# A change to a kernel

A Trainium2 kernel in raw Bass. Each change is traced through the code before it is run; then its result is given, and at the end why.

## The inputs

The reference program's inputs, by name, type and shape:

~~~text
x: float32 [8, 64, 64, 192]
L0_conv_W_in: float32 [768, 192]
L0_conv_conv_w: float32 [384, 1, 3, 3]
L0_conv_conv_b: float32 [384]
L0_conv_x_proj_weight: float32 [2, 70, 384]
L0_conv_A_logs: float32 [12]
L0_conv_Ds: float32 [12]
L0_conv_dt_bias: float32 [12]
L0_conv_init_states: float32 [12, 64, 32]
L0_conv_W_out: float32 [192, 384]
L0_conv_W1: float32 [768, 192]
L0_conv_b1: float32 [768]
L0_conv_W2: float32 [192, 768]
L0_conv_b2: float32 [192]
L1_conv_bn1_g: float32 [96]
L1_conv_bn1_b: float32 [96]
L1_conv_bn1_m: float32 [96]
L1_conv_bn1_v: float32 [96]
L1_conv_bn2_g: float32 [96]
L1_conv_bn2_b: float32 [96]
L1_conv_bn2_m: float32 [96]
L1_conv_bn2_v: float32 [96]
L1_conv_bn3_g: float32 [96]
L1_conv_bn3_b: float32 [96]
L1_conv_bn3_m: float32 [96]
L1_conv_bn3_v: float32 [96]
L1_conv_conv1_w: float32 [3, 3, 96, 96]
L1_conv_conv1_b: float32 [96]
L1_conv_conv2_w: float32 [3, 3, 96, 96]
L1_conv_conv2_b: float32 [96]
L1_conv_conv3_w: float32 [1, 1, 96, 96]
L1_conv_conv3_b: float32 [96]
L1_conv_ln_g: float32 [96]
L1_conv_ln_b: float32 [96]
L1_conv_in_proj_w: float32 [384, 96]
L1_conv_conv2d_w: float32 [3, 3, 1, 192]
L1_conv_conv2d_b: float32 [192]
L1_conv_x_proj_w: float32 [4, 38, 192]
L1_conv_dt_proj_w: float32 [4, 192, 6]
L1_conv_dt_proj_b: float32 [4, 192]
L1_conv_A_logs: float32 [4, 192, 16]
L1_conv_Ds: float32 [4, 192]
L1_conv_out_norm_g: float32 [192]
L1_conv_out_norm_b: float32 [192]
L1_conv_out_proj_w: float32 [96, 192]
~~~

## The kernel

This version passes the check below. Parts that the changes do not touch are left out, as marked.

~~~python
from contextlib import ExitStack
import numpy as np
import concourse.bass as bass
from concourse import mybir
F32 = mybir.dt.float32
BF = mybir.dt.bfloat16
ALU = mybir.AluOpType
ACT = mybir.ActivationFunctionType
L = 4096
PADW = 66
PADN = PADW * PADW
MUL, ADD, SUB, MAX = ALU.mult, ALU.add, ALU.subtract, ALU.max
# ... lines 13 to 29 left out
UNITS = [(k, c, d, g) for k in range(4) for c in (range(4) if k < 2 else range(3, -1, -1))
         for d in range(6) for g in range(4)]
NU = len(UNITS)
LAG = 3
NA, NH, NHC, NBR, NPT = 5, 3, 3, 2, 2
NP = 3
AHEAD = 3
W_SSD, W_F, W_CHAIN = 0.7, 1.0, 0.5
def parts(name, i):
    if name in ("a.load", "a.side", "b.fetch", "b.store", "c.load", "e.load", "e.norm", "g.load", "h.load"):
        return [0.0]
# ... lines 41 to 51 stand in the diff
        "e.inproj": [0.9] * 4, "e.side": [0.0], "e.conv": [0.86] * NTAP + [None], "e.silu": [0.0],
        "f.begin": [5 * W_CHAIN],
        "f.project": [1.7 * W_F] * 2 + [None] if i % 2 == 0 else [None],
        "f.steps": [0.9 * W_F] * 4 + [0.5 * W_F] * 2,
# ... lines 56 to 62 stand in the diff
        self.steps = []
    def step(self, name, i=0):
        for p, cost in enumerate(parts(name, i)):
# ... lines 66 to 68 left out
    def pipeline(self, n, *stages):
        for r in range(n + len(stages) - 1):
            for s in range(len(stages) - 1, -1, -1):
                if stages[s] and 0 <= r - s < n:
                    yield from self.step(stages[s], r - s)
    def woven(self, n, load, *stages):
        for r in range(n + len(stages)):
            left = [self.step(stages[s], r - s - 1) for s in range(len(stages) - 1, -1, -1)
                    if stages[s] and 0 <= r - s - 1 < n]
            while left:
                for g in list(left):
                    cost = next(g, None)
                    if cost is None:
                        left.remove(g)
                    else:
                        yield cost
            if load and r < n:
                yield from self.step(load, r)
# ... lines 87 to 93 stand in the diff
        yield from self.woven(8, "c.load", "c.gate", "c.outp", "c.mlp", "c.mlp2")
    def layer1(self):
        yield from self.step("d.begin")
        for i in range(8):
# ... lines 98 to 112 stand in the diff
    o = Order()
# ... lines 114 to 119 left out
    total = sum(rest())
    o.steps.clear()
    left, at = rest(), 0.0
    if scan:
        n = 0
        for u in range(NU + LAG + 1):
            for p in range(3):
                o.steps.append(("s", u, p))
                n += 1
                while at < total * n / 1155:
                    cost = next(left, None)
                    at = float("inf") if cost is None else at + cost
# ... lines 132 to 137 stand in the diff
        return [("a_xT", 2 * i + 1), ("a_xT", 2 * i + 2)]
    if name == "a.project":
# ... lines 140 to 147 stand in the diff
    if name == "b.setup" and p == 2:
# ... lines 149 to 157 left out
    if name == "c.outp":
# ... lines 159 to 166 stand in the diff
        return [("e_ipb", 1)]
    if name in ("e.mean", "g.mean") and p == 0:
# ... lines 169 to 175 left out
    if name == "f.project" and i % 2 == 0 and p < 2:
# ... lines 177 to 184 stand in the diff
    "rim": {"a": 1, "d": 1, "e": 1},
# ... lines 186 to 203 left out
DMAS = {"weights": None, "xt0": None, "xt1": None,
# ... lines 205 to 211 left out
        "xlo0": {"d": 48}, "xlo1": {"d": 48}, "xlo2": {"d": 32},
        "zo0": {"e": 128}, "zo1": {"e": 128},
        "xco": {"f": 32}, "xdo": {"f": 256},
        **{f"pp{j}": {"f": 16 * len(range(j, 32, 3))} for j in range(3)},
        **{f"dl{j}": {"f": 128} for j in range(4)},
        "bc0": {"s": 256}, "bc1": {"s": 256}, "pt0": {"s": 48 * 48}, "pt1": {"s": 48 * 48},
        **{f"de{j}": {"s": 16 * len(range(j, NU, NA))} for j in range(NA)},
        "ys0": {"s": 768}, "ys1": {"s": 768},
        "gy": {"g": 192}, "gy2": {"g": 768}, "gxc": {"g": 128},
        "hi0": {"h": 192}, "hi1": {"h": 192}, "ho0": {"h": 64}, "ho1": {"h": 64}}
class Round:
    def __init__(self, K, scan=None, fin=None, pre=None):
        self.K, self.scan, self.fin, self.pre = K, scan, fin, pre
        self.phases = (("g", "h") if fin else ()) + (tuple("abcdef") if pre else ()) + (("s",) if scan else ())
        self.steps = order_of(scan is not None, fin is not None, pre is not None)
        self.use, uses = {}, []
        for step in self.steps:
            for j, (name, n) in enumerate(emptied(*step)):
# ... lines 230 to 235 stand in the diff
            for f in self.phases:
                if f == phase:
                    break
                n += of.get(f, 0)
        return self.K.S[name], n
    def bank(self, step, j=0):
        return self.K.PB[self.use[step, j] % NP]
    def before(self, step, j=0):
# ... lines 244 to 247 left out
        return sum(of.get(f, 0) for f in self.phases)
class Memory:
    def __init__(self, t, size):
        self.t, self.size, self.at = t, size, 0
# ... lines 252 to 256 left out
class Tiles:
    def __init__(self, nc, A, ctx):
# ... lines 259 to 265 left out
        self.S = {n: ctx.enter_context(nc.semaphore(n)) for n in COMPUTE}
# ... lines 267 to 277 left out
        self.dld = dram("dld", (2, 4, 192, L))
# ... lines 279 to 295 left out
        self.M192 = sb("M192", [96, 96])
        self.ONE = sb("ONE", [128, 2])
# ... lines 298 to 304 left out
        self.H = sb("H", [128, NH, 1024])
# ... lines 306 to 308 left out
        self.CR = sb("CR", [128, 24])
        self.YS = sb("YS", [128, 2, 256])
        self.PU = ps("PU", [128, 2, 1024])
        self.PY = ps("PY", [128, 256])
        self.PB = [ps(f"PB{i}", [128, 512]) for i in range(NP)]
        T0 = self.T0 = sb("T0", [128, 3, 512])
        T1 = self.T1 = sb("T1", [128, 3, 512])
        XT = self.XT = sb("XT", [96, 2, 2, 512])
        XI = self.XI = sb("XI", [128, 2, 4, 192])
        B2 = self.B2 = sb("B2", [96, 2, 512])
        X2 = self.X2 = sb("X2", [96, 2, 512])
# ... lines 320 to 322 left out
        ra, rb = both()
# ... lines 324 to 328 left out
        self.TK0 = [rb(524) for _ in range(2)]
        self.PRK = rb(384)
        ra, rb = both()
# ... lines 332 to 342 left out
        ra, rb = both()
# ... lines 344 to 355 left out
        ra, rb = both()
# ... lines 357 to 360 left out
        ra, rb = both()
# ... lines 362 to 369 left out
        ra, rb = both()
        HW_ = 1024
        flat = [t[0:96].rearrange("p a n -> p (a n)")[:, 0:HW_] for t in (T0, T1, B2, X2)] + \
            [XT[:, i, :, :].rearrange("p a n -> p (a n)") for i in range(2)]
        bufs = flat + [ra(HW_, 96) for _ in range(2)]
        self.R0, self.E0 = bufs[0:4], bufs[4:8]
        self.PP = [t.bitcast(BF).rearrange("p (a n) -> p a n", a=3)
                   for t in (ra(3 * HW_ // 2, 96), ra(3 * HW_ // 2, 96), PX[0:96, 0:3 * HW_ // 2])]
        self.XD = [XI[:, i, :, :].rearrange("p a c -> p (a c)")[:, 0:512] for i in range(2)] + \
            [ra(512) for _ in range(6)]
        self.xpw = ra(512, 96).rearrange("p (m k c) -> p m k c", m=2, k=2)
        self.dtw = self.WD[:, :].rearrange("p (k c) -> p k c", k=2)
        ra, rb = both()
        self.XM = ra(2 * L, 96).rearrange("p (j l) -> p j l", j=2)
# ... lines 384 to 389 left out
    def vec(self, name, i=0, n=1, P=96):
        a = VCOL[name][0] + i
        return self.V[0:P, a:a + n]
# ... lines 393 to 399 left out
def strip(i):
    return slice(i * 512, (i + 1) * 512)
# ... lines 402 to 420 left out
    if phase not in R.phases:
# ... lines 422 to 430 left out
def tensor_round(K, R):
    pe, S, nc = K.nc.tensor, K.S, K.nc
    def bank(step, j=0):
        held = R.before(step, j)
        if held:
            pe.wait_ge(*held)
        return R.bank(step, j)
    def mm(out, w, x, start, stop):
        return nc.tensor.matmul(out, w, x, start=start, stop=stop, skip_group_check=True)
    def a_turn(i, p):
# ... lines 441 to 448 left out
    def a_project(i, j):
# ... lines 450 to 452 left out
        pb = bank(("a.project", i, j))
# ... lines 454 to 456 left out
    def a_conv(m, tap):
# ... lines 458 to 464 left out
        if tap < NTAP:
            pb = R.bank(("a.conv", m, 0))
# ... lines 467 to 482 stand in the diff
    def b_setup(_, p):
        if p == 1:
# ... lines 485 to 488 left out
            mm(p2[:, 0:384], K.ONES, K.S0, True, True).then_inc(S["b_pe"], 1)
# ... lines 490 to 495 left out
    def b_prepare(u, hf):
        c, k = divmod(u, 2)
        if hf == 0:
            tk, po = K.TK[u % 5], (0, 384)[k]
# ... lines 500 to 506 left out
        pb = bank(("b.prepare", u, hf), 1 - hf)
# ... lines 508 to 514 left out
        pb = bank(("b.mix", u, 0))
        pe.wait_ge(S["b_cb"], u + 1)
        mm(pb[:, 0:128], cc[:, 128:256], cc[:, 0:128], True, True).then_inc(S["b_g"], 1)
    def b_out(u, p):
        k = u % 2
        tk, po = K.TK[u % 5], (0, 384)[k]
# ... lines 521 to 538 left out
    def c_gate(i, p):
# ... lines 540 to 547 left out
        pb = bank(("c.gate", i, p))
# ... lines 549 to 559 left out
        pb = bank(("c.outp", i, m))
# ... lines 561 to 563 left out
    def c_mlp(i, j):
        xo = K.XO[i % 3]
        pe.wait_ge(S["c_xo"], 2 * i + 2)
        pb = bank(("c.mlp", i, j))
# ... lines 568 to 579 stand in the diff
    def d_conv1(i, tap):
# ... lines 581 to 610 left out
        pb = bank(("e.mean", i, 0))
# ... lines 612 to 614 left out
        pb = bank(("e.var", i, 0))
# ... lines 616 to 623 left out
        pb = bank(("e.inproj", i, e))
# ... lines 625 to 636 left out
        kk, v = divmod(p, 8)
# ... lines 638 to 642 left out
        pb = bank(("f.project", p, part))
# ... lines 644 to 647 left out
    def f_steps(p, part):
        kk, v = divmod(p, 8)
# ... lines 650 to 655 left out
        pb = bank(("f.steps", p, part))
# ... lines 657 to 682 left out
    def g_mean(i, p):
        if p == 0:
# ... lines 685 to 688 left out
            t.then_inc(S["mean"], 1)
    def g_var(i, p):
        pb = bank(("g.var", i, 0))
        pe.wait_ge(*R.at("sq", 2 * i + 2, "g"))
# ... lines 693 to 705 stand in the diff
            s1 = slice(512 + (q2 * 2 + q) * 128, 512 + (q2 * 2 + q + 1) * 128)
            mm(o, K.XT[:, i % 2, 0, s_], K.WP[:, 0:192], True, False)
            mm(o, K.XT[:, i % 2, 1, s_], K.WP[:, 192:384], False, False)
            mm(o, K.LB[i % 2][:, s_], K.PERM[:, 0:192], False, False)
# ... lines 710 to 722 stand in the diff
    ac, S = K.nc.scalar, K.S
# ... lines 724 to 727 left out
    ac.activation(K.DV0[:, 0:12], K.V[:, a0:a0 + 12], ACT.Exp).then_inc(S["b_act"], 1)
    ac.wait_ge(S["b_dve"], 3)
    ac.activation(K.DV0[0:96, 41:44], K.DV0[0:96, 38:41], ACT.Sqrt).then_inc(S["b_act"], 1)
def scalar_round(K, R):
    ac, S = K.nc.scalar, K.S
    def act(out, in_, f, **kw):
        return ac.activation(out, in_, f, **kw)
    def a_begin(_, p):
        take_over(ac, R, before_first(R))
    def a_turn(i, p):
# ... lines 738 to 745 left out
    def a_project(i, j):
# ... lines 747 to 753 left out
        act(rows8(o), tap_rows(img, i, 7), ACT.Identity, bias=bias, scale=K.WH[0:P, w + 7:w + 8])
        act(rows8(o8), tap_rows(img, i, 8), ACT.Copy, scale=K.WH[0:P, w + 8:w + 9]).then_inc(S["taps"], 1)
    def conv_tanh(ph, m, P):
        ac.wait_ge(*R.at("half", m + 1, ph))
        if m >= 3:
            ac.wait_ge(*R.at("silu", m - 2, ph))
        act(K.T0[0:P, m % 3, :], K.T1[0:P, m % 3, :], ACT.Tanh).then_inc(S["tanh"], 1)
# ... lines 761 to 765 left out
        side_taps("a", m, 128, K.XP[:, j], 9 * j, K.DV0[:, 15 + j:16 + j], i)
# ... lines 767 to 781 stand in the diff
        act(K.PRK[:, c * 12:c * 12 + 12].rearrange("p (k h) -> p k h", k=2),
            pb2[:, 0:140].rearrange("p (k c) -> p k c", k=2)[:, :, 64:70], ACT.Copy).then_inc(S["a_tk"], 1)
    def b_setup(_, p):
        if p == 0:
            take_over(ac, R, "a")
            act(K.S1, K.PRK, ACT.Abs).then_inc(S["b_act"], 1)
            ac.wait_ge(S["b_act"], 1)
            act(K.S1, K.S1, ACT.Exp, scale=-1.0).then_inc(S["b_act"], 1)
            ac.wait_ge(S["b_act"], 2)
            act(K.S1, K.S1, ACT.Ln, bias=K.ONE[:, 0:1]).then_inc(S["b_act"], 1)
# ... lines 792 to 797 left out
    def b_prepare(u, hf):
# ... lines 799 to 808 left out
    def c_begin(_, p):
        take_over(ac, R, "b")
    def c_gate(i, p):
# ... lines 812 to 820 left out
        pb = R.bank(("c.mlp", i, j))
# ... lines 822 to 828 left out
    def d_in(i, p):
# ... lines 830 to 832 left out
        act(K.YP[:, 0, 1 + 8 * i:9 + 8 * i, 1:65], rows8(K.XT[:, i % 2, 0, :]), ACT.Identity,
            bias=K.DV0[0:96, 35:36], scale=K.DV0[0:96, 32:33]).then_inc(S["d_in"], 1)
# ... lines 835 to 875 left out
    def e_inproj(i, e):
        pb = R.bank(("e.inproj", i, e))
# ... lines 878 to 881 left out
        if e < 2:
            act(K.YP[:, e, 1 + 8 * i:9 + 8 * i, 1:65], rows8(pb[0:96, :]), ACT.Identity,
                bias=K.IPW[:, e:e + 1]).then_inc(S["e_rows"], 1)
# ... lines 885 to 902 left out
    def f_project(p, part):
        kk, v = divmod(p, 8)
# ... lines 905 to 912 left out
        act(K.XD[i], R.bank(("f.project", p, part))[:, :], ACT.Copy).then_inc(S["f_xd"], 1)
    def f_steps(p, part):
        kk, v = divmod(p, 8)
        m = v % 2
        if part == 0 and p >= 2:
            ac.wait_ge(S["f_x2"], 2 * p - 2)
            for u in (2 * p, 2 * p + 1):
                ac.wait_ge(S[f"dl{u % 4}"], 16 * (u // 4))
        if part < 4:
            i, h = divmod(part, 2)
            u, o = 2 * p + h, strip(i)
            pb = R.bank(("f.steps", p, part))
            bias = K.vec("dtb1", (kk + 2 * h) * 2 + m)
            ac.wait_ge(S["f_dt"], 4 * p + part + 1)
            act(K.E0[u % 4][:, o], pb[0:96, :], ACT.Abs, bias=bias).then_inc(S["f_st"], 1)
            act(K.R0[u % 4][:, o], pb[0:96, :], ACT.Relu, bias=bias).then_inc(S["f_st"], 1)
        else:
            u = 2 * p + part - 4
            ac.wait_ge(S["f_st"], 2 * (4 * p + 2 + part - 4) + 1)
            act(K.E0[u % 4], K.E0[u % 4], ACT.Exp, scale=-1.0).then_inc(S["f_exp"], 1)
    def f_split(p, part):
        if part == 0:
            for u in (2 * p, 2 * p + 1):
                ac.wait_ge(S["f_exp"], u + 1)
                act(K.E0[u % 4], K.E0[u % 4], ACT.Ln, bias=K.ONE[0:96, 0:1]).then_inc(S["f_ln"], 1)
        elif part < 3:
            u = 2 * p + part - 1
            ac.wait_ge(S["f_sum"], 2 * u + 2)
            if u >= 3:
                ac.wait_ge(S[f"pp{u % 3}"], 16 * (u // 3))
            act(K.PP[u % 3][:, 0, :], K.E0[u % 4], ACT.Copy).then_inc(S["f_p0"], 1)
        elif part < 5:
            u = 2 * p + part - 3
            ac.wait_ge(S["f_x1"], u + 1)
            act(K.PP[u % 3][:, 1, :], K.E0[u % 4], ACT.Copy).then_inc(S["f_p1"], 1)
    def s_decay(u):
        k, c, d, g = UNITS[u]
        ai = k * 24 + d * 4 + g
        ac.wait_ge(S[f"de{u % NA}"], 16 * (u // NA + 1))
        act(K.dA[:, u % NA, :], K.dA[:, u % NA, :], ACT.Exp, scale=K.A1[:, ai:ai + 1]).then_inc(S["s_exp"], 1)
    def s_slot(u, p):
# ... lines 954 to 967 stand in the diff
                ac.wait_ge(S["s_sum"], w + 1)
                if v >= 2:
                    ac.wait_ge(S[f"ys{v % 2}"], 16 * (v // 2))
                act(K.YS[:, v % 2, :], K.PY[:, :], ACT.Copy).then_inc(S["s_y"], 1)
    def g_mean(i, p):
        if p == 1:
            ac.wait_ge(*R.at("xm", 2 * i + 2, "g"))
            if i >= 1:
                ac.wait_ge(*R.at("var", i, "g"))
            for j in range(2):
                act(K.T0[0:96, j, :], K.XM[:, j, strip(i)], ACT.Square).then_inc(S["sq"], 1)
    def g_var(i, p):
        ac.wait_ge(*R.at("var", i + 1, "g"))
        act(K.VR[:, strip(i)], R.bank(("g.var", i, 0))[0:96, :], ACT.Copy).then_inc(S["vr"], 1)
    def g_rstd(_, p):
        if p == 0:
            ac.wait_ge(*R.at("vr", 8, "g"))
            act(K.VR, K.VR, ACT.Ln, bias=K.ONE[0:96, 1:2]).then_inc(S["rstd"], 1)
        else:
            ac.wait_ge(*R.at("rstd", 1, "g"))
            act(K.VR, K.VR, ACT.Exp, scale=-0.5).then_inc(S["rstd"], 1)
    def h_gates(i, p):
        if p < 2:
            m = 2 * i + p
# ... lines 992 to 1013 stand in the diff
    v, S = K.nc.vector, K.S
# ... lines 1015 to 1032 left out
    d0, _ = K.col("ds0")
    v.tensor_tensor(DV0[:, 12:15], V[:, d0:d0 + 3], V[:, d0 + 3:d0 + 6], ADD)
    c0, _ = K.col("cb")
    v.tensor_scalar(DV0[:, 15:18], V[:, c0:c0 + 3], 0.5, None, MUL)
    c0, _ = K.col("b1")
# ... lines 1038 to 1041 left out
    c0, _ = K.col("cdb")
# ... lines 1043 to 1046 left out
    c0, _ = K.col("ds1")
# ... lines 1048 to 1062 left out
def vector_round(K, R):
    v, S, DV0 = K.nc.vector, K.S, K.DV0
    def tt(out, a, b, op):
        return v.tensor_tensor(out, a, b, op)
    def stt(out, a, s, b, op0, op1):
        return v.scalar_tensor_tensor(out, a, s, b, op0, op1)
# ... lines 1069 to 1092 left out
    def a_silu(m, p):
        if p:
            return
        i, j = divmod(m, 3)
        v.wait_ge(*R.at("tanh", m + 1, "a"))
        if i:
            v.wait_ge(S["a_tproj"], 4 * i)
            v.wait_ge(S[f"xj{j}"], 16 * i)
        stt(K.XJ[j], K.T0[:, m % 3, :], 1.0, K.T1[:, m % 3, :], ADD, MUL).then_inc(S["silu"], 1)
# ... lines 1102 to 1146 left out
        pb = R.bank(("b.mix", u, 0))
# ... lines 1148 to 1174 left out
    def c_begin(_, p):
        take_over(v, R, "b")
    def c_gate(i, p):
# ... lines 1178 to 1181 left out
        pb = R.bank(("c.gate", i, p))
# ... lines 1183 to 1186 left out
        else:
# ... lines 1188 to 1194 left out
            stt(K.YG[j], t0, 0.5, t1, MUL, MUL).then_inc(S["c_yr"], 1)
    def c_outp(i, m):
        v.wait_ge(S["c_out"], 2 * i + m + 1)
        if i >= 3:
            v.wait_ge(S["c_x1"], 2 * (i - 3) + 2)
        v.wait_ge(*R.at(f"xt{i % 2}", 16 * (i // 2 + 1), "c"))
        tt(K.XO[i % 3][:, strip(m)], R.bank(("c.outp", i, m))[0:96, :], K.XT[:, i % 2, m, :], ADD).then_inc(S["c_xo"], 1)
    def c_mlp(i, j):
        m = 6 * i + j
        v.wait_ge(S["c_hact"], m + 1)
        if i >= 2:
# ... lines 1206 to 1219 stand in the diff
        borders(K.YP, 2, 96)
    def e_begin(_, p):
        if p == 0:
            take_over(v, R, "d")
        else:
            v.wait_ge(*R.at("weights", 16, "e"))
            v.tensor_scalar(K.wig, K.wip, K.vec("lng"), None, MUL).then_inc(S["e_wg"], 1)
            borders(K.YP, 2, 96)
    def e_mean(i, p):
        v.wait_ge(*R.at("mean", i + 1, "e"))
        tt(K.XM1[:, strip(i)], K.XT[:, i % 2, 0, :], R.bank(("e.mean", i, 0))[0:96, :], SUB).then_inc(S["xm"], 1)
# ... lines 1231 to 1249 left out
    def e_silu(m, p):
# ... lines 1251 to 1254 left out
        stt(K.C1[:, j, strip(i)], K.T0[0:96, m % 3, :], 1.0, K.T1[0:96, m % 3, :], ADD, MUL).then_inc(S["silu"], 1)
    def f_begin(_, p):
        take_over(v, R, "e")
    def f_split(p, part):
        kk, v_ = divmod(p, 8)
        q4, m = divmod(v_, 2)
        if 1 <= part <= 2:
            h = part - 1
            u = 2 * p + h
            r, e = K.R0[u % 4], K.E0[u % 4]
            v.wait_ge(S["f_ln"], u + 1)
            v.wait_ge(S["f_st"], 2 * (4 * p + 2 + h) + 2)
            tt(r, r, e, ADD).then_inc(S["f_sum"], 1)
            v.wait_ge(S["f_sum"], 2 * u + 1)
            if kk == 0:
                tt(e, r, K.C1[:, m, q4 * 1024:(q4 + 1) * 1024], MUL).then_inc(S["f_sum"], 1)
            else:
                tt(e.rearrange("p (w h) -> p w h", h=64), r.rearrange("p (w h) -> p w h", h=64),
                   K.C1T[:, m, q4 * 16:(q4 + 1) * 16, :], MUL).then_inc(S["f_sum"], 1)
        elif 3 <= part <= 4:
            u = 2 * p + part - 3
            x = K.E0[u % 4]
            v.wait_ge(S["f_sum"], 2 * u + 2)
            v.wait_ge(S["f_p0"], u + 1)
            tt(x, x, K.PP[u % 3][:, 0, :], SUB).then_inc(S["f_x1"], 1)
    def s_slot(u, p):
        if p == 0 and 1 <= u <= NU:
            w = u - 1
            k, c, d, g = UNITS[w]
            gi = d * 4 + g
# ... lines 1285 to 1295 left out
            v.tensor_tensor_scan(h, a, x, 0.0 if first else K.CR[:, gi:gi + 1], MUL, ADD).then_inc(S["s_scan"], 1)
# ... lines 1297 to 1323 left out
    def h_gates(i, p):
        m = 2 * i + p
        if p < 2:
# ... lines 1327 to 1331 left out
            tt(K.XT[:, i % 2, p, :], K.XM[:, p, strip(i)], K.VR[:, strip(i)], MUL).then_inc(S["h_n"], 1)
        if p:
# ... lines 1334 to 1337 left out
            tt(o, o, K.ZB[i % 2][:, strip(j)], MUL).then_inc(S["h_gate"], 1)
    do = {"a.begin": a_begin, "a.conv": a_conv, "a.silu": a_silu, "b.setup": b_setup, "b.mix": b_mix, "b.out": b_out,
          "c.begin": c_begin, "c.gate": c_gate, "c.outp": c_outp, "c.mlp": c_mlp, "c.mlp2": c_mlp2,
# ... lines 1341 to 1347 stand in the diff
    po, S = K.nc.gpsimd, K.S
    def a_begin(_, p):
        take_over(po, R, before_first(R))
        for i in range(27):
            po.tensor_scalar(K.DG0[:, i, :], K.IDENT, K.WH[:, i:i + 1], 1.0, MUL, MUL).then_inc(S["diag"], 1)
    def side(ph, m, P):
        o = K.T1[0:P, m % 3, :]
        po.wait_ge(*R.at("taps", m + 1, ph))
        po.tensor_tensor(o, o, K.PX[0:P, strip(m % 3)], ADD).then_inc(S["side"], 1)
    def a_side(m, p):
        side("a", m, 128)
    def b_setup(_, p):
        if p == 0:
            take_over(po, R, "a")
    def b_prepare(u, hf):
# ... lines 1363 to 1365 left out
        tk, xo = K.TK[u % 5], (70, 0)[k]
# ... lines 1367 to 1375 left out
    def c_begin(_, p):
        take_over(po, R, "b")
    def c_gate(i, p):
# ... lines 1379 to 1394 left out
    def f_split(p, part):
        if 3 <= part <= 4:
            u = 2 * p + part - 3
            pp = K.PP[u % 3]
            po.wait_ge(S["f_p1"], u + 1)
            po.tensor_tensor(pp[:, 2, :], K.E0[u % 4], pp[:, 1, :], SUB).then_inc(S["f_x2"], 1)
    def s_slot(u, p):
        if p == 0 and 1 <= u <= NU:
            w = u - 1
            po.wait_ge(S["s_scan"], w + 1)
            if w >= NHC:
                po.wait_ge(S["s_sum"], w - NHC + 1)
            po.tensor_tensor(K.HC[:, w % NHC, :], K.H[:, w % NH, :], K.BR[:, (w // 24) % NBR, 1, :],
                             MUL).then_inc(S["s_mulC"], 1)
    def g_begin(_, p):
        if p:
            if p == 1:
                po.wait_ge(S["gy"], 192)
            s = slice((p - 1) * 1024, p * 1024)
            po.tensor_tensor(K.RB[0:96, s], K.RB[0:96, s], K.RA[0:96, s], ADD).then_inc(S["g_y13"], 1)
# ... lines 1415 to 1421 stand in the diff
    sp, S, A = K.nc.sync, K.S, K.A
# ... lines 1423 to 1431 left out
def sync_round(K, R):
    sp, S, A = K.nc.sync, K.S, K.A
    b, par = R.pre if R.pre else (None, None)
    fb, fp = R.fin if R.fin else (None, None)
    tkv = K.tkd.rearrange("(i p) c -> i p c", p=128)
# ... lines 1437 to 1443 left out
    def dma(out, in_, name):
        return sp.dma_start(out, in_).then_inc(S[name], 16)
    def a_begin(_, p):
# ... lines 1447 to 1449 left out
    def a_load(i, p):
        if i >= 2:
            sp.wait_ge(S["a_turn"], 2 * (i - 2) + 2)
        dma(K.XI[:, i % 2, :, :], xv[i], f"xin{i % 2}")
    def a_turn(i, p):
# ... lines 1455 to 1457 left out
    def a_silu(m, p):
        i, j = divmod(m, 3)
# ... lines 1460 to 1469 stand in the diff
            sp.wait_ge(S["b_dve"], 6)
# ... lines 1471 to 1501 left out
    def c_begin(_, p):
# ... lines 1503 to 1507 left out
    def c_load(i, p):
# ... lines 1509 to 1515 left out
        dma(K.Y1.rearrange("p (q c) -> p q c", q=4), yv[1, i], "y01")
# ... lines 1517 to 1523 stand in the diff
    def d_begin(_, p):
# ... lines 1525 to 1554 left out
    def f_project(p, part):
        kk, v = divmod(p, 8)
        if v % 2 == 0 and part:
            i = v + part - 1
            sp.wait_ge(S["f_xd"], 8 * kk + i + 1)
            dma(K.bcd[par, kk::2, :, strip(i)], K.XD[i][64:128, :], "xdo")
    def f_split(p, part):
        kk, v = divmod(p, 8)
        q4, m = divmod(v, 2)
        rows, cols = slice(m * 96, m * 96 + 96), slice(q4 * 1024, (q4 + 1) * 1024)
        if part in (2, 3):
            h = part - 2
            u = 2 * p + h
            sp.wait_ge(S["f_sum"], 2 * u + 1)
            dma(K.dld[par, kk + 2 * h, rows, cols], K.R0[u % 4], f"dl{u % 4}")
        if part in (4, 5):
            h = part - 4
            u = 2 * p + h
            sp.wait_ge(S["f_x2"], u + 1)
            dma(K.ptd[par, kk + 2 * h, :, rows, cols].rearrange("a c t -> c a t"), K.PP[u % 3], f"pp{u % 3}")
    def fetch_bc(n):
        k, c, _, _ = UNITS[24 * n]
# ... lines 1577 to 1583 left out
        k, c, d, _ = UNITS[4 * n]
# ... lines 1585 to 1597 left out
        k, c, d, _ = UNITS[4 * n]
# ... lines 1599 to 1636 left out
    def h_load(i, p):
        if i == 0:
            sp.wait_ge(S["g_all"], 40)
            sp.wait_ge(*R.at("mean", 8, "g"))
        if i >= 2:
            sp.wait_ge(S["h_gate"], 2 * (i - 2) + 2)
            sp.wait_ge(S["h_mm"], 2 * (i - 2) + 2)
# ... lines 1644 to 1659 stand in the diff
        if R.landed(name):
# ... lines 1661 to 1666 left out
def run_round(K, scan=None, fin=None, pre=None):
    R = Round(K, scan, fin, pre)
# ... lines 1669 to 1676 left out
        K = Tiles(nc, A, ctx)
# ... lines 1678 to 1681 left out
        run_round(K, pre=(0, 0))
        run_round(K, scan=(0, 0), pre=(1, 1))
# ... lines 1684 to 1688 left out
        run_round(K, scan=(NB - 1, 1), fin=(NB - 2, 0))
        run_round(K, fin=(NB - 1, 1))
# ... lines 1691 to 1693 left out
        x, _ = CCOL[name]
# ... lines 1695 to 1787 left out
~~~

## The check

Each version is built for the chip and then run in the instruction-level simulator with its race detector on. The run must end, and the outputs must be finite and agree with the reference within bounds. A version can fail by a data race, a semaphore race, a deadlock, NaN or inf, wrong values, a read of memory that it has not written, or a refusal by the build. The simulator fills memory that was never written with NaN and refuses most reads of bytes that still belong to an earlier tile.

## Change 1, to the kernel above

~~~diff
--- before.py
+++ after.py
@@ -41,11 +41,11 @@
     return {
         "a.begin": [2.0], "a.turn": [1.0, None], "a.project": [1.7] * 3,
         "a.conv": [0.86] * NTAP + [None],
-        "a.silu": [0.0] + ([1.8] * 4 + [None] if i % 3 == 2 else [None]),
+        "a.silu": [0.0, None], "a.tokens": [1.8] * 4 if i % 3 == 2 else [],
         "b.setup": [18 * W_CHAIN, 8 * W_CHAIN, 12 * W_CHAIN],
         "b.prepare": [0.7 * W_SSD] * 2, "b.mix": [0.5 * W_SSD], "b.out": [1.2 * W_SSD, 0.8 * W_SSD],
         "c.begin": [5 * W_CHAIN], "c.gate": [1.7, 0.5] * 3 + [None], "c.outp": [2.6] * 2,
-        "c.mlp": [1.7] * 6, "c.mlp2": [5.1] * 2 + [None],
+        "c.mlp": [1.7] * 6, "c.mlp2": [0.0] * 2 + [5.1] * 2 + [None],
         "d.begin": [5 * W_CHAIN], "d.in": [0.5],
         "d.conv1": [0.86] * 9 + [None], "d.conv2": [0.86] * 9 + [None], "d.conv3": [0.9, None],
         "e.begin": [5 * W_CHAIN, 1.0], "e.mean": [0.9], "e.var": [0.9], "e.rstd": [6 * W_CHAIN] * 2,
@@ -56,7 +56,7 @@
         "f.split": [0.5 * W_F] + [1.0 * W_F] * 2 + [0.5 * W_F] * 2 + [None],
         "g.begin": [25 * W_CHAIN] + [3 * W_CHAIN] * 8, "g.total": [1.0], "g.mean": [1.0] * 2,
         "g.var": [1.0], "g.rstd": [6 * W_CHAIN] * 2,
-        "h.gates": [1.0] * 2 + [None], "h.final": [3.2] * 2 + [None],
+        "h.gates": [1.0] * 2 + [None], "h.final": [0.0] * 2 + [3.2] * 2 + [None],
     }[name]
 class Order:
     def __init__(self):
@@ -87,7 +87,7 @@
     def layer0(self):
         yield from self.step("a.begin")
         yield from self.woven(8, "a.load", "a.turn", "a.project")
-        yield from self.pipeline(24, "a.side", None, "a.conv", "a.silu")
+        yield from self.pipeline(24, "a.side", "a.conv", None, "a.silu", "a.tokens")
         yield from self.step("b.setup")
         yield from self.woven(64, "b.fetch", None, "b.prepare", "b.mix", "b.out", "b.store")
         yield from self.step("c.begin")
@@ -98,15 +98,15 @@
             yield from self.step("d.in", i)
         yield from self.pipeline(8, "d.conv1", None, "d.conv2", "d.conv3")
         yield from self.step("e.begin")
-        yield from self.woven(8, "e.load", "e.mean", "e.var")
+        yield from self.woven(8, "e.load", "e.mean", None, "e.var")
         yield from self.step("e.rstd")
         yield from self.woven(8, None, "e.norm", "e.inproj")
-        yield from self.pipeline(16, "e.side", None, "e.conv", "e.silu")
+        yield from self.pipeline(16, "e.side", "e.conv", None, "e.silu")
         yield from self.step("f.begin")
         yield from self.woven(16, None, "f.project", "f.steps", "f.split")
     def last(self):
         yield from self.step("g.begin")
-        yield from self.woven(8, "g.load", "g.total", "g.mean", "g.var")
+        yield from self.woven(8, "g.load", "g.total", "g.mean", None, "g.var")
         yield from self.step("g.rstd")
         yield from self.woven(8, "h.load", "h.gates", "h.final")
 def order_of(scan, fin, pre):
@@ -132,6 +132,33 @@
     for _ in left:
         pass
     return o.steps
+LAGS = {
+    "PE": {None: 0},
+    "ACT": {None: 1, "a.conv": 3, "e.conv": 3, "e.mean": 3, "g.mean": 3, "h.gates": 3, "f.split": 3, ("f.split", 0): 1,
+            "b.setup": 0, "b.prepare": 0},
+    "DVE": {None: 2, "b.setup": 0, "b.mix": 0, "b.out": 0},
+    "POOL": {None: 0, "a.side": 2, "e.side": 2, "f.split": 4},
+    "SP": {None: 3, "f.split": 5, "b.setup": 0, "b.fetch": 0, "b.store": 0},
+}
+def delayed(steps, lags):
+    out, waiting, at, phase, floor, last = [], [], 0, None, 0, 0
+    for n, (name, i, p) in enumerate(steps):
+        if name == "s":
+            at += 1
+            due = sorted(w for w in waiting if w[0] <= at)
+            waiting = [w for w in waiting if w[0] > at]
+            out += [steps[w[1]] for w in due]
+            out.append((name, i, p))
+            continue
+        if name[0] != phase:
+            phase, floor = name[0], last
+        due = max(floor, at + lags.get((name, p), lags.get(name, lags[None])))
+        last = max(last, due)
+        if due <= at:
+            out.append((name, i, p))
+        else:
+            waiting.append((due, n))
+    return out + [steps[w[1]] for w in sorted(waiting)]
 def emptied(name, i, p):
     m = i
     if name == "a.turn" and p == 0:
@@ -140,8 +167,8 @@
         return [("a_rows", 3 * i + p + 1)]
     if name == "a.conv" and p == 0:
         return [("half", m + 1)]
-    if name == "a.silu" and i % 3 == 2 and 1 <= p <= 4:
-        c = 4 * (i // 3) + p - 1
+    if name == "a.tokens":
+        c = 4 * (i // 3) + p
         return [("a_tk", 2 * c + 1), ("a_tk", 2 * c + 2)]
     if name == "b.setup" and p == 1:
         return [("b_dve", 9), ("b_act", 4)]
@@ -159,8 +186,8 @@
         return [("c_xo", 2 * i + p + 1)]
     if name == "c.mlp":
         return [("c_hact", 6 * i + p + 1)]
-    if name == "c.mlp2" and p < 2:
-        return [("c_x1", 2 * i + p + 1)]
+    if name == "c.mlp2" and 2 <= p < 4:
+        return [("c_x1", 2 * i + p - 1)]
     if name in ("d.conv1", "d.conv2", "d.conv3") and p == 0:
         return [({"d.conv1": "d_y1", "d.conv2": "d_y2", "d.conv3": "d_xl"}[name], i + 1)]
     if name == "e.begin" and p == 1:
@@ -177,8 +204,8 @@
         return [("f_xd", i + p + 1)]
     if name == "f.steps" and p < 4:
         return [("f_st", 2 * (4 * i + p) + 2)]
-    if name == "h.final" and p < 2:
-        return [("h_copy", 2 * i + p + 1)]
+    if name == "h.final" and 2 <= p < 4:
+        return [("h_copy", 2 * i + p - 1)]
     return []
 SHARED = {
     "weights": {"a": 32, "c": 64, "d": 48, "e": 16, "f": 16},
@@ -230,6 +257,8 @@
                 self.use[step, j] = len(uses)
                 uses.append(self.at(name, n, step[0][0]))
         self.uses = uses
+    def order(self, engine):
+        return delayed(self.steps, LAGS[engine]) if self.scan is not None else self.steps
     def at(self, name, n, phase):
         if name in SHARED:
             of = SHARED[name]
@@ -467,16 +496,14 @@
             t = mm(pb[:, :], K.DG0[:, j * 9 + tap, :], tap_rows(K.XP[:, j], i, tap), tap == 0, tap == NTAP - 1)
             if tap == NTAP - 1:
                 t.then_inc(S["conv"], 1)
-    def a_silu(m, p):
-        if m % 3 < 2 or not 1 <= p <= 4:
-            return
-        q, c = p - 1, 4 * (m // 3) + p - 1
+    def a_tokens(m, q):
+        c = 4 * (m // 3) + q
         qs = slice(q * 128, (q + 1) * 128)
         pe.wait_ge(*R.at("silu", m + 1, "a"))
-        pb = bank(("a.silu", m, p), 0)
+        pb = bank(("a.tokens", m, q), 0)
         for j in range(3):
             pe.transpose(pb[:, j * 128:(j + 1) * 128], K.XJ[j][:, qs], K.IDENT)
-        pb2 = bank(("a.silu", m, p), 1)
+        pb2 = bank(("a.tokens", m, q), 1)
         for j in range(3):
             t = mm(pb2[:, 0:140], K.XJ[j][:, qs], K.wxp[:, j, :], j == 0, j == 2)
         t.then_inc(S["a_tproj"], 1)
@@ -568,12 +595,13 @@
         for k in range(2):
             t = mm(pb[:, :], K.w1[:, k, j * 128:(j + 1) * 128], xo[:, k * 512:(k + 1) * 512], k == 0, k == 1)
         t.then_inc(S["c_h"], 1)
-    def c_mlp2(i, m):
-        if m == 2:
+    def c_mlp2(i, p):
+        if not 2 <= p < 4:
             return
+        m = p - 2
         if m == 0:
             pe.wait_ge(S["c_hs"], 6 * i + 6)
-        pb = bank(("c.mlp2", i, m))
+        pb = bank(("c.mlp2", i, p))
         for j in range(6):
             t = mm(pb[0:96, :], K.w2[:, j, m * 96:(m + 1) * 96], K.HB[i % 2][j], j == 0, j == 5)
         t.then_inc(S["c_mlp"], 1)
@@ -693,13 +721,14 @@
         for j in range(2):
             t = mm(pb[0:96, :], K.M192[:, :], K.T0[0:96, j, :], j == 0, j == 1)
         t.then_inc(S["var"], 1)
-    def h_final(i, q2):
-        if q2 == 2:
+    def h_final(i, p):
+        if not 2 <= p < 4:
             return
+        q2 = p - 2
         if q2 == 0:
             pe.wait_ge(S["h_gate"], 2 * i + 2)
             pe.wait_ge(S[f"hi{i % 2}"], 48 * (i // 2 + 1))
-        pb = bank(("h.final", i, q2))
+        pb = bank(("h.final", i, p))
         for q in range(2):
             o = pb[:, q * 192:(q + 1) * 192]
             s_ = slice((q2 * 2 + q) * 128, (q2 * 2 + q + 1) * 128)
@@ -710,13 +739,13 @@
             mm(o, K.XB[i % 2][:, s_], K.PERM[:, 384:576], False, False)
             t = mm(o, K.XB[i % 2][:, s1], K.PERM[:, 576:768], False, True)
         t.then_inc(S["h_mm"], 1)
-    do = {"a.turn": a_turn, "a.project": a_project, "a.conv": a_conv, "a.silu": a_silu, "b.setup": b_setup,
+    do = {"a.turn": a_turn, "a.project": a_project, "a.conv": a_conv, "a.tokens": a_tokens, "b.setup": b_setup,
           "b.prepare": b_prepare, "b.mix": b_mix, "b.out": b_out, "c.gate": c_gate, "c.outp": c_outp,
           "c.mlp": c_mlp, "c.mlp2": c_mlp2, "d.conv1": d_conv1, "d.conv2": d_conv2, "d.conv3": d_conv3,
           "e.begin": e_begin, "e.mean": e_mean, "e.var": e_var, "e.inproj": e_inproj, "e.conv": e_conv,
           "f.project": f_project, "f.steps": f_steps, "s": s_slot, "g.mean": g_mean, "g.var": g_var,
           "h.final": h_final}
-    for name, i, p in R.steps:
+    for name, i, p in R.order("PE"):
         if name in do:
             do[name](i, p)
 def scalar_setup(K):
@@ -767,15 +796,13 @@
     def a_conv(m, tap):
         if tap == NTAP:
             conv_tanh("a", m, 128)
-    def a_silu(m, p):
-        if m % 3 < 2 or not 1 <= p <= 4:
-            return
-        c = 4 * (m // 3) + p - 1
+    def a_tokens(m, p):
+        c = 4 * (m // 3) + p
         tk = K.TK0[c % 2]
         ac.wait_ge(S["a_tproj"], c + 1)
         if c >= 2:
             ac.wait_ge(S[f"tko{c % 2}"], 16 * (c // 2))
-        pb, pb2 = R.bank(("a.silu", m, p), 0), R.bank(("a.silu", m, p), 1)
+        pb, pb2 = R.bank(("a.tokens", m, p), 0), R.bank(("a.tokens", m, p), 1)
         act(tk[:, 70:454], pb[:, 0:384], ACT.Copy).then_inc(S["a_tk"], 1)
         act(tk[:, 0:70], pb2[:, 0:70], ACT.Copy)
         act(tk[:, 454:524], pb2[:, 70:140], ACT.Copy)
@@ -954,14 +981,14 @@
         if p == 0:
             if u == 0:
                 s_decay(0)
-            if 1 <= u <= NU:
-                w = u - 1
-                k, c, d, g = UNITS[w]
-                gi, e = d * 4 + g, 1023 if k < 2 else 0
-                ac.wait_ge(S["s_scan"], w + 1)
-                act(K.CR[:, gi:gi + 1], K.H[:, w % NH, e:e + 1], ACT.Copy).then_inc(S["s_last"], 1)
         if p == 1 and u + 1 < NU:
             s_decay(u + 1)
+        if p == 1 and 2 <= u < NU + 2:
+            w = u - 2
+            k, c, d, g = UNITS[w]
+            gi, e = d * 4 + g, 1023 if k < 2 else 0
+            ac.wait_ge(S["s_scan"], w + 1)
+            act(K.CR[:, gi:gi + 1], K.H[:, w % NH, e:e + 1], ACT.Copy).then_inc(S["s_last"], 1)
         if p == 2:
             if LAG <= u < NU + LAG and UNITS[u - LAG][3] == 3:
                 w, v = u - LAG, (u - LAG) // 4
@@ -992,22 +1019,23 @@
             o = K.XT[:, i % 2, p, :]
             ac.wait_ge(S["h_n"], m + 1)
             act(o, o, ACT.Identity, bias=K.vec("onb", p), scale=K.vec("ong", p)).then_inc(S["h_g"], 1)
-    def h_final(i, q2):
-        if q2 == 2:
+    def h_final(i, p):
+        if not 2 <= p < 4:
             return
+        q2 = p - 2
         ac.wait_ge(S["h_mm"], 2 * i + q2 + 1)
         if i >= 2:
             ac.wait_ge(S[f"ho{i % 2}"], 16 * (i // 2))
         act(K.XI[:, i % 2, 2 * q2:2 * q2 + 2, :],
-            R.bank(("h.final", i, q2))[:, 0:384].rearrange("p (q c) -> p q c", q=2), ACT.Copy).then_inc(S["h_copy"], 1)
+            R.bank(("h.final", i, p))[:, 0:384].rearrange("p (q c) -> p q c", q=2), ACT.Copy).then_inc(S["h_copy"], 1)
     do = {"a.begin": a_begin, "a.turn": a_turn, "a.project": a_project, "a.side": a_side, "a.conv": a_conv,
-          "a.silu": a_silu, "b.setup": b_setup, "b.prepare": b_prepare, "c.begin": c_begin, "c.gate": c_gate,
+          "a.tokens": a_tokens, "b.setup": b_setup, "b.prepare": b_prepare, "c.begin": c_begin, "c.gate": c_gate,
           "c.mlp": c_mlp, "d.begin": d_begin, "d.in": d_in, "d.conv1": d_conv1, "d.conv2": d_conv2,
           "d.conv3": d_conv3, "e.begin": e_begin, "e.mean": e_mean, "e.var": e_var, "e.rstd": e_rstd,
           "e.inproj": e_inproj, "e.side": e_side, "e.conv": e_conv, "f.begin": f_begin, "f.project": f_project,
           "f.steps": f_steps, "f.split": f_split, "s": s_slot, "g.mean": g_mean, "g.var": g_var,
           "g.rstd": g_rstd, "h.gates": h_gates, "h.final": h_final}
-    for name, i, p in R.steps:
+    for name, i, p in R.order("ACT"):
         if name in do:
             do[name](i, p)
 def vector_setup(K):
@@ -1206,14 +1234,14 @@
             v.wait_ge(S["c_mlp"], 2 * (i - 2) + 2)
         stt(K.HB[i % 2][j], K.MA[m % 2], 1.0, K.MB[m % 2], ADD, MUL).then_inc(S["c_hs"], 1)
     def c_mlp2(i, p):
-        if p == 2:
+        if not 2 <= p < 4:
             return
-        m = p
+        m = p - 2
         xo, xs = K.XO[i % 3], K.XS[i % 2]
         v.wait_ge(S["c_mlp"], 2 * i + m + 1)
         if i >= 2:
             v.wait_ge(S[f"x1o{i % 2}"], 16 * (i // 2))
-        stt(xs[:, strip(m)], R.bank(("c.mlp2", i, m))[0:96, :], K.vec("b2", m), xo[:, strip(m)],
+        stt(xs[:, strip(m)], R.bank(("c.mlp2", i, p))[0:96, :], K.vec("b2", m), xo[:, strip(m)],
             ADD, ADD).then_inc(S["c_x1"], 1)
     def d_begin(_, p):
         take_over(v, R, "c")
@@ -1341,7 +1369,7 @@
           "d.begin": d_begin, "e.begin": e_begin, "e.mean": e_mean, "e.norm": e_norm, "e.inproj": e_inproj,
           "e.conv": e_conv, "e.silu": e_silu, "f.begin": f_begin, "f.split": f_split, "s": s_slot,
           "g.total": g_total, "g.mean": g_mean, "h.gates": h_gates}
-    for name, i, p in R.steps:
+    for name, i, p in R.order("DVE"):
         if name in do:
             do[name](i, p)
 def gpsimd_round(K, R):
@@ -1415,7 +1443,7 @@
     do = {"a.begin": a_begin, "a.side": a_side, "b.setup": b_setup, "b.prepare": b_prepare, "c.begin": c_begin,
           "c.gate": c_gate, "d.begin": d_begin, "e.begin": e_begin, "e.side": e_side, "f.begin": f_begin,
           "f.split": f_split, "s": s_slot, "g.begin": g_begin}
-    for name, i, p in R.steps:
+    for name, i, p in R.order("POOL"):
         if name in do:
             do[name](i, p)
 def sync_setup(K):
@@ -1460,10 +1488,10 @@
         if p == 1:
             sp.wait_ge(*R.at("silu", m + 1, "a"))
             dma(K.xc0[j, :, strip(i)], K.XJ[j], f"xj{j}")
-        if p >= 2:
-            c = 4 * i + p - 2
-            sp.wait_ge(S["a_tk"], 2 * c + 2)
-            dma(tkv[c], K.TK0[c % 2], f"tko{c % 2}")
+    def a_tokens(m, p):
+        c = 4 * (m // 3) + p
+        sp.wait_ge(S["a_tk"], 2 * c + 2)
+        dma(tkv[c], K.TK0[c % 2], f"tko{c % 2}")
     def b_setup(_, p):
         if p == 0:
             take_over(sp, R, "a")
@@ -1517,7 +1545,7 @@
         dma(K.XT[:, i % 2, :, :], K.xTd[:, :, strip(i)].rearrange("k p n -> p k n"), f"xt{i % 2}")
         dma(K.XCR[i % 2].rearrange("p (j n) -> p j n", j=3), K.xc0[:, :, strip(i)].rearrange("j p n -> p j n"), f"xc{i % 2}")
     def c_mlp2(i, p):
-        if p == 2:
+        if p == 4:
             sp.wait_ge(S["c_x1"], 2 * i + 2)
             dma(K.x1d[par, :, :, strip(i)].rearrange("k p n -> p k n"), K.XS[i % 2].rearrange("p (k n) -> p k n", k=2),
                 f"x1o{i % 2}")
@@ -1644,16 +1672,16 @@
         dma(K.ZB[i % 2].rearrange("p (j n) -> p j n", j=2), K.zd[fp, :, :, strip(i)].rearrange("j p n -> p j n"), f"hi{i % 2}")
         dma(K.XB[i % 2].rearrange("p (j n) -> p j n", j=2), K.x1d[fp, :, :, strip(i)].rearrange("j p n -> p j n"), f"hi{i % 2}")
         dma(K.LB[i % 2], K.xld[fp, :, strip(i)], f"hi{i % 2}")
-    def h_final(i, q2):
-        if q2 == 2:
+    def h_final(i, p):
+        if p == 4:
             sp.wait_ge(S["h_copy"], 2 * i + 2)
             dma(ov[i], K.XI[:, i % 2, :, :], f"ho{i % 2}")
-    do = {"a.begin": a_begin, "a.load": a_load, "a.turn": a_turn, "a.silu": a_silu, "b.setup": b_setup,
+    do = {"a.begin": a_begin, "a.load": a_load, "a.turn": a_turn, "a.silu": a_silu, "a.tokens": a_tokens, "b.setup": b_setup,
           "b.fetch": b_fetch, "b.store": b_store, "c.begin": c_begin, "c.load": c_load, "c.mlp2": c_mlp2,
           "d.begin": d_begin, "d.in": d_in, "d.conv3": d_conv3, "e.begin": e_begin, "e.load": e_load,
           "e.inproj": e_inproj, "f.begin": f_begin, "f.project": f_project, "f.split": f_split, "s": s_slot,
           "g.begin": g_begin, "g.load": g_load, "h.load": h_load, "h.final": h_final}
-    for name, i, p in R.steps:
+    for name, i, p in R.order("SP"):
         if name in do:
             do[name](i, p)
     for name in DMAS:
~~~

### Trace

1. Hunks in order, without judgement.
- `parts`: the token parts leave `a.silu` for a new step `a.tokens`; `c.mlp2` and `h.final` gain two leading 0.0 parts.
- `layer0`, `layer1`, `last`: a `None` stage moves after `a.conv` and `e.conv`, and one is put between `e.mean`/`e.var` and `g.mean`/`g.var`; `a.tokens` is a new last stage.
- `LAGS`, `delayed`, `Round.order`: each engine gets its own order when a scan is present.
- `emptied`: bank keys for `a.tokens`, and for `c.mlp2` and `h.final` at p 2 and 3.
- PE, ACT, DVE, SP handlers: renaming and index shifts; `a_tk`, `c_x1`, `h_copy` keep their counts.
- ACT `s_slot`: the `CR` copy moves from slot w+1, p 0, to slot w+2, p 1, after `s_decay(u + 1)`.
- All five round loops iterate `R.order(...)`.

2. Renamed steps. `c = 4 * (i // 3) + p` with p 0..3 gives c 0..3 at i=2 and 28..31 at i=23, as before. PE and ACT both use `("a.tokens", m, q)` with j 0 and 1, matching the two entries in `emptied`. For `c.mlp2` p=2 gives `("c_x1", 2*i+1)` and p=3 gives `2*i+2`; SP stores at p==4. The `h.final` indices match likewise.

3. Does splitting tokens from silu break `XJ`? `a_silu` for m=3i waits `a_tproj` ≥ 4i. In the pipeline tokens m=3i-1 runs in round 3i+3, before silu(3i) in that round. For m=3 the wait is 4, and tokens(2) in round 6 gives 4. The DVE line `v.wait_ge(S["a_tproj"], 4 * i)` closes it.

4. `T0`/`T1` have three slots. In round r silu(r-3) precedes conv(r-1) and side(r). Tanh waits `silu` ≥ m-2, which is silu(m-3), the slot's former user. The first reuse, m=3, needs silu(0), which does not depend on tanh(3). That closes.

5. The `CR` copy. Scan w writes `H[w % 3]`; the copy for w is now at slot w+2, the scan that reuses the slot is w+3 at slot w+4. Carry column `gi` is reused 24 units later. For w=0 the copy is in slot 2; for w=383 it is in slot 385, within the 388 slots. ACT reaches `s_decay(u + 1)` first, but its `dA` slot belonged to unit u-4, long scanned. No cycle appears; the DVE waits on `s_last` are in lines left out.

6. `delayed`. An `s` step raises `at`, emits due items, then appends itself. Lag 1 therefore means before the next `s`, lag 3 after two more. Items are sorted by (due, n), so a lag-1 step can overtake an earlier lag-3 step of the same engine and phase. A pair where the overtaking step needs the overtaken one is dangerous.

7. Such a pair exists on ACT: `"g.mean": 3` against `g.var`, which takes the default 1. The ACT part of `g.mean` p 1 does two squares, `.then_inc(S["sq"], 1)`. PE `g_var` does `pe.wait_ge(*R.at("sq", 2 * i + 2, "g"))`, then increments `var`. ACT `g_var` does `ac.wait_ge(*R.at("var", i + 1, "g"))`. With square(i) at third t and var(i) at t', the dues are t+3 and t'+1. The safe order needs t' - t ≥ 2. Question: is that always met?

8. Middle trips: after `g.mean`(3) p 1 in round 5 comes a full round of 4.0 cost before `g.var`(3) in round 7. With about 1 cost per third that is safe. The tail is shorter: round 9 holds var(5), mean(7) p0, mean(7) p1; round 10 only var(6); round 11 var(7). The distance from p1 to var(7) is 1.0 + 1.0 = 2.0 cost.

9. The cost per third is total/1155. All costs are printed; `NTAP` is not, but `side_taps` does taps 7 and 8 of nine, so it is taken as 7.
- `last`: 24.5 + 8 + 16 + 8 + 6 + 16 + 51.2 = 129.7.
- `layer0`: 2 + 8 + 40.8 + 144.48 + 57.6 + 19 + 174.72 + 2.5 + 52.8 + 41.6 + 81.6 + 81.6 = 706.7.
- `layer1`: 137.54 for d, 3.5 + 7.2 + 7.2 + 6 + 28.8 + 96.32 for e, 159.3 for f, giving 445.86.
A round with scan, fin and pre totals 1282.26, or 1.11018 per third.

10. Position in that round, with `last` placed first as `self.phases` puts g and h before a. `g.mean`(7) p1 is appended at 24.5 + 8 (total) + 15 (mean) + 6 (var) = 53.5. `g.var`(7) is appended at 55.5. Divided by 1.11018 these are 48.19 and 49.99, so `at` is 49 and 50, a distance of 1. The ACT dues are 52 for square(7) and 51 for the copy of var(7). ACT meets `wait var 8` first; PE's var(7) waits `sq` 16; those two increments stand behind ACT's own wait. The Trainium skill's PSUM page says ScalarE's queue is strict FIFO, so ACT cannot pass the wait. This is a cycle.

11. How firm is it? The margin is 0.009 cost (50 thirds is 55.509). It also needs a round with scan, fin and pre; lines 1684 to 1688 and `rest()` are left out. The printed calls around the gap go from `scan=(0, 0), pre=(1, 1)` to `scan=(NB - 1, 1), fin=(NB - 2, 0)`, which fits such rounds between but does not prove them.

12. The same pair in e: `e.mean`(7) to `e.var`(7) is 1.8 cost. With pre alone (1152.56, 0.99789 per third) the positions are 861.26 and 863.06, distance 2. With fin they are 890.97 and 892.59, also 2. Both are in order, narrowly. In the round with fin and scan only, a third holds 0.112 cost and the distance is large.

13. Rounds without scan use `self.steps`. There ACT square(i) waits for `var` ≥ i, which PE does one round later; PE's g.var(i-1) needs only square(i-1), earlier on ACT. Its bank, three uses back, is g.mean(i-1)'s, emptied by DVE's `xm`. This runs.

14. `h.gates` at lag 3 against `h.final`: from gates(0) p1 to `h.final`(0) p 2 is 3.0 cost, 2.7 thirds, so PE has passed the `s` steps that ACT needs. The tail has 6.4 cost of final(6) between. That closes.

15. Weighing: renames, `XJ`, `T0`, `CR` and the banks hold. The ranking fault is ACT's copy of `g.var`(7) overtaking the squares it depends on, in a round holding scan, fin and pre. It would occur on every schedule, since the orders are fixed at build. The forecast is a deadlock; the doubt is whether such a round exists and the narrow margin.

Verdict before the run: it deadlocks (chance of passing: 36 in 100).

### Result

The version deadlocked.

~~~text
DeadlockException: Deadlock detected!
simulate(): machine quiescent with 5 timeline(s) still parked — deadlock:
  Core 0: ACT waits for PE, PE waits for DVE, DVE waits for ACT.
  The program has branches, so an instruction said to be still to come may never run.
  Core 0: ACT is stuck at I-19111 (EventSemaphore, just before kernel.py:763): a_tproj (Sem104) is 28 and must be >= 29. PE I-11747 (Matmult, kernel.py:468) would add 1, but comes 6 instructions after I-11740, where PE is stuck; 67 more instructions would add to it.
  Core 0: PE is stuck at I-11740 (EventSemaphore, just before kernel.py:505): silu (Sem183) is 23 and must be >= 24. DVE I-23287 (TensorScalarPtr, kernel.py:1096) would add 1, but comes 1 instruction after I-23286, where DVE is stuck; 96 more instructions would add to it.
  Core 0: DVE is stuck at I-23286 (EventSemaphore, just before kernel.py:1096): tanh (Sem182) is 23 and must be >= 24. ACT I-19118 (Activation, kernel.py:763) would add 1, but comes 6 instructions after I-19111, where ACT is stuck; 96 more instructions would add to it.
  Core 0: PL is stuck at I-28139 (EventSemaphore, just before kernel.py:1435): s_scan (Sem163) is 77 and must be >= 78. DVE I-23293 (TensorScalarPtr, kernel.py:1324) would add 1, but comes 4 instructions after I-23286, where DVE is stuck; 1458 more instructions would add to it.
  Core 0: SP is stuck at I-29849 (DMACopy, kernel.py:1473): silu (Sem183) is 23 and must be >= 24. DVE I-23287 (TensorScalarPtr, kernel.py:1096) would add 1, but comes 1 instruction after I-23286, where DVE is stuck; 96 more instructions would add to it.
~~~

## Trying a fix

ACT waits for `a_tproj` 29 in `a_tokens(23, 0)`; PE, before that projection, waits for `silu` 24; DVE waits for `tanh` 24, which ACT adds 6 instructions later. In `LAGS`, ACT delays `a.conv` by 3 but `a.tokens` by the default 1. The last convolution is followed only by zero-cost `a.silu` rounds, so `a.tokens(23)` is appended at the same `at` and overtakes it. A repair must supply distance for both ACT's order and PE's undelayed wait; a larger ACT lag would supply only the former, so costs go on `a.silu` 22 and 23. The same slip threatens `f.steps` p 0: it waits for `f_x2`, which needs ACT's `f.split` p 4, only 2.0 cost earlier. Lag 2 keeps that order at distance 1.

~~~diff
--- before.py
+++ after.py
@@ -42,5 +42,5 @@
         "a.begin": [2.0], "a.turn": [1.0, None], "a.project": [1.7] * 3,
         "a.conv": [0.86] * NTAP + [None],
-        "a.silu": [0.0, None], "a.tokens": [1.8] * 4 if i % 3 == 2 else [],
+        "a.silu": [0.0 if i < 22 else 2.5, None], "a.tokens": [1.8] * 4 if i % 3 == 2 else [],
         "b.setup": [18 * W_CHAIN, 8 * W_CHAIN, 12 * W_CHAIN],
         "b.prepare": [0.7 * W_SSD] * 2, "b.mix": [0.5 * W_SSD], "b.out": [1.2 * W_SSD, 0.8 * W_SSD],
@@ -135,5 +135,5 @@
 LAGS = {
     "PE": {None: 0},
-    "ACT": {None: 1, "a.conv": 3, "e.conv": 3, "e.mean": 3, "g.mean": 3, "h.gates": 3, "f.split": 3, ("f.split", 0): 1,
+    "ACT": {None: 1, "a.conv": 3, "e.conv": 3, "e.mean": 3, "g.mean": 3, "h.gates": 3, "f.split": 2, ("f.split", 0): 1,
             "b.setup": 0, "b.prepare": 0},
     "DVE": {None: 2, "b.setup": 0, "b.mix": 0, "b.out": 0},
~~~

Each cost of 2.5 spans at least two thirds, so tanh(23), silu(23) and the tokens come due in dependency order on ACT, DVE and PE. The added 5.0 stretches the schedule and moves every later step; the narrow `e.mean` to `e.var` and `g.mean` to `g.var` distances likely stay at 2. The left-out `s` handlers and another tail that this deadlock hid are the remaining risk, so the odds are moderately good. Chance of passing: 62 in 100.

The patched version deadlocked.

~~~text
DeadlockException: Deadlock detected!
simulate(): machine quiescent with 28 timeline(s) still parked — deadlock:
  core 0 I-77927: parked on DeviceAcquire { device: Engine { engine: PE, component: WAIT_STAGE }, role: OTHER, parts: DeviceParts { mask: 65535, mode: 0 } }
  core 0 I-77927: parked on SemWait { wait: SyncWait { sync_type: semaphore, id: 163, ant_name: Some("s_scan"), wait_mode: sem_ge_imm, wait_value: Some(93), wait_reg: None }, receive_overhead_ns: 29 }
  core 0 I-77928: parked on DeviceAcquire { device: Engine { engine: PE, component: WAIT_STAGE }, role: OTHER, parts: DeviceParts { mask: 65535, mode: 0 } }
  core 0 I-77930: parked on DeviceAcquire { device: Engine { engine: PE, component: WAIT_STAGE }, role: OTHER, parts: DeviceParts { mask: 65535, mode: 0 } }
[cut]
~~~

### A second try, on top of the first

The first fault is gone: the run ends much later, where the cut message shows I-77927 waiting for `s_scan` 93. That is likely the round with scan and fin only, where a third holds 129.7 / 1155 = 0.112 cost. ACT squares of `g.mean`(1) p 1 wait for `var` 1, because `g.var`(0) still reads `T0`. The added `None` puts `g.var`(0) a round later: cost 31.5, third 281, against cost 30.5, third 272. ACT stops at its due 275, before `s_decay(92)`, so scan 93 never runs and PE never reaches third 281. This repair is to put `g.var`(i-1) before square i, with `T0` kept as the squares' one buffer, yet keep two thirds between square i and `g.var`(i). Dropping this `None` gives the first; shifting cost onto `g.mean` p 1 gives the second with the sum unchanged.

~~~diff
--- before.py
+++ after.py
@@ -55,6 +55,6 @@
         "f.steps": [0.9 * W_F] * 4 + [0.5 * W_F] * 2,
         "f.split": [0.5 * W_F] + [1.0 * W_F] * 2 + [0.5 * W_F] * 2 + [None],
-        "g.begin": [25 * W_CHAIN] + [3 * W_CHAIN] * 8, "g.total": [1.0], "g.mean": [1.0] * 2,
-        "g.var": [1.0], "g.rstd": [6 * W_CHAIN] * 2,
+        "g.begin": [25 * W_CHAIN] + [3 * W_CHAIN] * 8, "g.total": [1.0], "g.mean": [0.5, 2.3],
+        "g.var": [0.2], "g.rstd": [6 * W_CHAIN] * 2,
         "h.gates": [1.0] * 2 + [None], "h.final": [0.0] * 2 + [3.2] * 2 + [None],
     }[name]
@@ -107,5 +107,5 @@
     def last(self):
         yield from self.step("g.begin")
-        yield from self.woven(8, "g.load", "g.total", "g.mean", None, "g.var")
+        yield from self.woven(8, "g.load", "g.total", "g.mean", "g.var")
         yield from self.step("g.rstd")
         yield from self.woven(8, "h.load", "h.gates", "h.final")
~~~

Each `g.var`(i-1) now opens the round in which square i is appended, and the 2.3 after `g.mean` p 1 spans two thirds even where a third holds 1.08 cost, so ACT's lag-1 copy cannot overtake the squares. The three costs still sum to 3.0, so every step after g keeps its place in the rounds that already ran. Left-out handlers of g and h under the small third are the remaining risk. Chance of passing: 76 in 100.

The patched version passed the check.

The run confirms the order at both places in the simulator; the patched version was not run on a chip. Both deadlocks are cured. The patch gives up the change's empty round before `g.var`, keeping a cost gap instead. The `f.split` lag of 2 was not tested alone. Another place to inspect is `woven(8, "e.load", "e.mean", None, "e.var")`, whose ACT handler is left out.

## Why change 1 failed

The deciding rule is in the code: `delayed` sorts by due time, and one engine's own order must not put a wait before what it needs. Before the change every engine walked `R.steps` in one order, with the tanh ahead of the tokens.

The second fault has its own rule. A wait for a step that stands later in the common order is met only if the other engine can reach that step without the `s` steps that the waiting engine's lag leaves behind its wait. ACT's squares of index i wait for `var` i, and PE's step for it stood a round later. ACT's lag of 3 spans that distance where a third holds about 1 cost, but not in a round with scan and fin only. The cut message names only the wait for `s_scan` 93; that ACT's square held it back is inferred from the counts, which fit, and from the passing patch. Before the change `g.var`(i-1) opened the round of square i, so no lag was needed.

The Trainium skill's PSUM page calls the ScalarE queue strict FIFO, so either order would hang a chip too (not run).

The trace in hindsight. The trace reached the outcome by a wrong cause. Step 6 had the right rule, but step 7 applied it to `g.mean`/`g.var`, and step 15, "The ranking fault is ACT's copy of `g.var`(7)", is false: the tokens pass the tanh. Step 3 checked tokens in the undelayed order only.

Steps 9 to 12, and the 2.7 thirds of step 14, rested on the guess `NTAP` = 7. That puts silu 23 near third 246, slot 82; the message has `s_scan` at 77. `NTAP` = 6 gives about slot 78, and 1.0804 per third: `g.mean`(7) at 50, `g.var`(7) at 52, distance 2, no overtaking (likely, not run).

Step 13 saw the wait that caused the second deadlock, but weighed it only for rounds without scan. Step 12 took the large distance of the round with fin and scan for safe, while that distance is what a backward wait cannot bear. On step 11's doubt, the first message's 1458 is 306 + 3 * 384 and its 96 is 16 + 2 * 40. Four rounds thus scan, and two later ones hold both scan and pre; that they also hold fin is likely.

To carry over. When each engine's steps are delayed by different lags, check every pair on one engine where a short-lag step needs a long-lag one through other engines, and count the cost between them everywhere, above all in the pipeline's tail, where zero-cost steps leave no gap. Check also each wait for a step later in the common order, in the round whose thirds hold the least cost.
